# A change to a kernel

A Trainium2 kernel in raw Bass. Each change is traced through the code before it is run; then its result is given, and at the end why.

## The inputs

From the reference program:

~~~python
kernel_name = 'mk_recurrent_d1_jaxref_r8_d2e35d'
~~~

The reference program's inputs, by name, type and shape:

~~~text
L0_attn_hidden_states: float32 [8, 512, 128]
L0_attn_position_embeddings: float32 [25, 128]
L0_attn_Wq: float32 [128, 128]
L0_attn_Wk: float32 [128, 128]
L0_attn_Wv: float32 [128, 128]
L0_attn_Wpost: float32 [128, 128]
L0_attn_Wrel: float32 [128, 128]
L0_attn_per_dim_scale: float32 [16]
L0_ffn_Wqkv: float32 [6, 128, 3072]
L0_ffn_q_scale: float32 [6, 64]
L0_ffn_k_scale: float32 [6, 64]
L0_ffn_Wo: float32 [6, 1024, 128]
L0_ffn_ln_g: float32 [6, 128]
L0_ffn_ln_b: float32 [6, 128]
L0_ffn_W1: float32 [6, 128, 682]
L0_ffn_b1: float32 [6, 682]
L0_ffn_W2: float32 [6, 341, 128]
L0_ffn_b2: float32 [6, 128]
~~~

## The kernel

This version passes the check below. Parts that the changes do not touch are left out, as marked.

~~~python
import math
from contextlib import ExitStack
import numpy as np
import concourse.bass as bass
from concourse import mybir
ALU = mybir.AluOpType
ACT = mybir.ActivationFunctionType
F32 = mybir.dt.float32
BF16 = mybir.dt.bfloat16
F32R = mybir.dt.float32r
AX_X = mybir.AxisListType.X
P = 128
B, S, D = 8, 512, 128
TB = S // P
# ... lines 15 to 25 left out
DEPTH, HEADS, DH, WIN = 6, 16, 64, 32
INNER = HEADS * DH
HP = HEADS // 2
HALF = DH // 2
# ... lines 30 to 37 left out
def constants():
    c = np.zeros((P, C_END), np.float32)
# ... lines 40 to 47 left out
    c[:, C_PAIR:C_PAIR + P] = p[:, None] // DH == p[None] // DH
# ... lines 49 to 53 left out
def rotary_tables():
    f = np.float32
    half = np.arange(0, DH, 2, dtype=f)
    inv_freq = (f(1.0) / f(10000.0) ** (half / f(DH))).astype(f)
    t = np.arange(S, dtype=f)
    freqs = t[:, None] * inv_freq[None]
    base = (half + f(0.4 * DH)) / f(1.4 * DH)
# ... lines 61 to 63 left out
    sign = np.where(np.arange(P) % DH < HALF, -1.0, 1.0).astype(f)[:, None]
# ... lines 65 to 68 left out
def build(nc, t, out):
    with ExitStack() as top:
        def sb(name, shape, dt=F32, ctx=top):
            return ctx.enter_context(nc.sbuf_tensor(name, shape, dt))
        sems = []
        def sem(name, keep=False):
            s = top.enter_context(nc.semaphore(name))
            if not keep:
                sems.append(s.num)
            return s
        ps = top.enter_context(nc.psum_tensor("ps", [P, 8, 512], F32))
# ... lines 80 to 83 left out
        d_raw = sem("d_raw", keep=True)
        d_in, d_out = sem("d_in"), sem("d_out")
# ... lines 86 to 91 left out
        s_zero, s_stat, s_var, s_rs, s_xn, s_tr, s_xt = (
            sem("s_zero"), sem("s_stat"), sem("s_var"), sem("s_rs"), sem("s_xn"), sem("s_tr"), sem("s_xt"))
        with ExitStack() as ctx:
            xnat = sb("xnat", [P, B, TB, D], ctx=ctx)
            stat = sb("stat", [P, TB, 6], ctx=ctx)
# ... lines 97 to 112 left out
            with nc.Fori(0, B) as b:
                with nc.Block(no_gpsimd_drain=True) as block:
                    @block.vector
                    def _(dve):
                        for k in range(TB):
                            nc.vector.bn_stats(stat[:, k, :], xnat[:, b, k, :]).then_inc(s_stat, 1)
                        dve.wait_ge(s_stat, TB)
                        for k in range(TB):
                            nc.vector.bn_aggr(mv[:, k, :], stat[:, k, :]).then_inc(s_stat, 1)
                        dve.wait_ge(s_stat, 2 * TB)
                        nc.vector.tensor_scalar(lnv[:], mv[:, :, 1], EPS, None, ALU.add).then_inc(s_var, 1)
                        dve.wait_ge(s_rs, 1)
                        for k in range(TB):
                            nc.vector.tensor_scalar(xn[:, k, :], xnat[:, b, k, :], mv[:, k, 0:1],
                                                    rstd[:, k:k + 1], ALU.subtract, ALU.mult).then_inc(s_xn, 1)
                    @block.scalar
                    def _(act):
# ... lines 130 to 132 left out
                        nc.scalar.activation(rstd[:], lnv[:], ACT.Exp, scale=-0.5).then_inc(s_rs, 1)
                        act.wait_ge(s_tr, 1)
                        nc.scalar.copy(xT[:, b, :], ps[:, 0, :]).then_inc(s_xt, 1)
                        act.wait_ge(s_xt, 1)
                        nc.scalar.copy(cx[:, bass.ds(b * SP + CCH, S)], xT[:, b, :])
# ... lines 138 to 144 left out
        with conf:
            chunked_attention(nc, t, conf, sb, sem, clear, con, ident, ps, cx, sT)
        with ExitStack() as ctx:
            transformer(nc, t, ctx, sb, sem, clear, con, ident, ps, xT, d_raw)
        s_z, s_y, s_t4, s_o = sem("s_z"), sem("s_y"), sem("s_t4"), sem("s_o")
        with ExitStack() as ctx:
            d_s = sem("d_s")
# ... lines 152 to 157 left out
            with nc.Fori(0, B) as b:
                with nc.Block(no_gpsimd_drain=True) as block:
                    @block.sync
                    def _(sp):
# ... lines 162 to 164 left out
                        sp.wait_ge(s_o, 1)
# ... lines 166 to 171 left out
                    def _(dve):
                        dve.wait_ge(s_z, 1)
                        dve.wait_ge(d_s, 16)
                        nc.vector.tensor_tensor(y[:], srow[:], z[:], ALU.mult).then_inc(s_y, 1)
                        dve.wait_ge(s_t4, 1)
                        dve.wait_ge(d_in, 16)
                        nc.vector.tensor_tensor(orow[:], ps[:, 0, :].rearrange("p (t d) -> p t d", t=TB),
                                                xrow[:], ALU.add).then_inc(s_o, 1)
# ... lines 180 to 186 left out
def chunked_attention(nc, t, ctx0, sb, sem, clear, con, ident, ps, cx, sT):
    d_st = sem("d_st")
    d_w, s_sp, s_ws, s_wt, s_we, s_re = (
        sem("d_w"), sem("s_sp"), sem("s_ws"), sem("s_wt"), sem("s_we"), sem("s_re"))
    with ExitStack() as ctx:
# ... lines 192 to 204 left out
        with nc.Block(no_gpsimd_drain=True) as block:
# ... lines 206 to 214 left out
            def _(dve):
                dve.wait_ge(d_w, 16 * (6 + CH))
                nc.vector.scalar_tensor_tensor(out=pds[:, 1:2], in0=pds[:, 0:1], scalar=-1.0, in1=pds[:, 0:1],
                                               op0=ALU.mult, op1=ALU.min).then_inc(s_sp, 1)
# ... lines 219 to 224 left out
                nc.vector.tensor_scalar(wqs[:], wnat[:, 0, :], pds[:, 5:6], Q_SCALE,
                                        ALU.mult, ALU.mult).then_inc(s_ws, 1)
# ... lines 227 to 229 left out
                nc.vector.tensor_tensor(relE[:], relT[:].unsqueeze(1).broadcast_to([P, CH, NPOS]),
                                        con[:, C_HM:C_HM + CH].unsqueeze(2).broadcast_to([P, CH, NPOS]),
                                        ALU.mult).then_inc(s_re, 1)
# ... lines 233 to 235 left out
            def _(act):
# ... lines 237 to 241 left out
                nc.scalar.copy(wqkv[:, 0:P], ps[:, 0, 0:P]).then_inc(s_we, 1)
                nc.scalar.mul(wqkv[:, P:2 * P], ps[:, 1, 0:P], K_SCALE).then_inc(s_we, 1)
                nc.scalar.copy(wqkv[:, 2 * P:], ps[:, 2, 0:P]).then_inc(s_we, 1)
                nc.scalar.copy(wpostT[:], ps[:, 3, 0:P]).then_inc(s_we, 1)
                nc.scalar.copy(wrelT[:], ps[:, 4, 0:P]).then_inc(s_we, 1)
                nc.scalar.copy(posT[:], ps[:, 5, 0:NPOS]).then_inc(s_we, 1)
# ... lines 248 to 273 left out
        s_ct, s_pj, s_ev, s_ed, s_mul, s_red, s_sc, s_sm, s_ot, s_oe, s_wp, s_so = (
            sem("s_ct"), sem("s_pj"), sem("s_ev"), sem("s_ed"), sem("s_mul"), sem("s_red"), sem("s_sc"),
            sem("s_sm"), sem("s_ot"), sem("s_oe"), sem("s_wp"), sem("s_so"))
        s_mulp = sem("s_mulp")
        def key_product(eng, c):
            return eng.tensor_tensor(
                prod[:, c % NPR, :].rearrange("p (h k d) -> p h k d", h=CH, k=CTX),
                qb[:, c, :].rearrange("p (h d) -> p h d", h=CH).unsqueeze(2).broadcast_to([P, CH, CTX, CD]),
                kv[:, :, 0, :].rearrange("p k (h d) -> p h k d", h=CH), ALU.mult)
        def value_product(eng, c):
            return eng.tensor_tensor(
                prod[:, c % NPR, :].rearrange("p (h d k) -> p h d k", h=CH, d=CD),
                sc[:, :, c, :].unsqueeze(2).broadcast_to([P, CH, CD, CTX]),
                kv[:, :, 1, :].rearrange("p k (h d) -> p h d k", h=CH), ALU.mult)
        def on_pool(c):
            return c % 2 == 1
        with nc.Fori(0, NTILE) as n:
            with nc.Block(no_gpsimd_drain=True) as block:
                @block.scalar
                def _(act):
                    nc.scalar.copy(ct[:], cx[:, bass.ds(n * TW, CCH + TW)]).then_inc(s_ct, 1)
                    for c in range(CCH):
                        act.wait_ge(s_pj, 3 * c + 1)
                        nc.scalar.copy(qb[:, c, :], ps[:, 3 * c % 6, 0:P])
                        nc.scalar.copy(kv[:, CCH + c, :, :].rearrange("p a d -> p (a d)"),
# ... lines 299 to 304 left out
                    for g in range(3):
                        act.wait_ge(s_ot, g + 1)
                        nc.scalar.copy(obT[:, 4 * g:4 * g + 4, :], ps[:, g, :].rearrange("p (c m) -> p c m", c=4)) \
                           .then_inc(s_oe, 1)
                    for g in range(3):
                        act.wait_ge(s_wp, g + 1)
                        nc.scalar.copy(so[:].rearrange("p m c -> p c m")[:, 4 * g:4 * g + 4, :],
# ... lines 312 to 316 left out
                def _(pe):
# ... lines 318 to 330 left out
                    for g in range(3):
# ... lines 332 to 334 left out
                        last.then_inc(s_ot, 1)
# ... lines 336 to 355 left out
                def _(dve):
                    nc.vector.tensor_copy(pm[:], con[:, bass.ds(n + C_PM, 1)]).then_inc(s_mul, 1)
                    dve.wait_ge(s_mul, 1)
                    for c in range(CCH):
# ... lines 360 to 365 left out
                        nc.vector.tensor_scalar(kv[:, c, :, :].rearrange("p a d -> p (a d)"),
                                                ps[:, k + 2, 0:2 * P], pm[:], None, ALU.mult).then_inc(s_ed, 1)
# ... lines 368 to 374 left out
                        nc.vector.tensor_reduce(dst, prod[:, c % NPR, :].rearrange(view, h=CH, i=dst.shape[2]),
                                                AX_X, ALU.add).then_inc(s_red, 1)
                    for c in range(CCH):
                        if on_pool(c):
                            dve.wait_ge(s_mulp, c // 2 + 1)
                        else:
                            if c >= NPR:
                                dve.wait_ge(s_red, c - NPR + 1)
                            key_product(nc.vector, c).then_inc(s_mul, 1)
                            done += 1
                        sums(c, "p (h i d) -> p h i d", sc[:, :, c, :])
                    dve.wait_ge(s_red, CCH)
                    nc.vector.tensor_tensor(sc[:].rearrange("p h c k -> p h (c k)"),
                                            sc[:].rearrange("p h c k -> p h (c k)"),
                                            rel[:, :, 0:CCH * CTX], ALU.add).then_inc(s_sc, 1)
                    dve.wait_ge(s_sc, 3)
                    rows = sc[:].rearrange("p h c k -> p (h c) k")
                    nc.vector.tensor_reduce(sm[:], rows, AX_X, ALU.add).then_inc(s_sm, 1)
                    dve.wait_ge(s_sm, 1)
                    nc.vector.reciprocal(ri[:], sm[:]).then_inc(s_sm, 1)
                    dve.wait_ge(s_sm, 2)
                    nc.vector.tensor_tensor(rows, rows, ri[:].unsqueeze(2).broadcast_to([P, CH * CCH, CTX]),
                                            ALU.mult).then_inc(s_sc, 1)
                    dve.wait_ge(s_sc, 4)
                    for c in range(CCH):
                        if on_pool(c):
                            dve.wait_ge(s_mulp, CCH // 2 + c // 2 + 1)
                        else:
                            dve.wait_ge(s_red, CCH + c - NPR + 1)
                            value_product(nc.vector, c).then_inc(s_mul, 1)
                            done += 1
                        sums(c, "p (h i k) -> p h i k", ob[:, c, :].rearrange("p (h d) -> p h d", h=CH))
            clear()
def transformer(nc, t, ctx, sb0, sem, clear, con, ident, ps, xT, d_raw):
    def sb(name, shape, dt=F32):
        return sb0(name, shape, dt, ctx=ctx)
    raw = sb("raw", [P, 3 * INNER])
    wh, wl = sb("wh", [P, 3 * INNER], F32R), sb("wl", [P, 3 * INNER], F32R)
    sh, sl = sb("sh", [P, 2 * INNER], F32R), sb("sl", [P, 2 * INNER], F32R)
    wo = sb("wo", [P, HP, D])
    w1h, w1l = sb("w1h", [P, 2 * DI], F32R), sb("w1l", [P, 2 * DI], F32R)
    w2 = sb("w2", [P, NJ, D])
    svec = sb("svec", [P, 4])
    vec = sb("vec", [P, 2 + 2 * NJ + 1])
    V_G, V_B, V_B1, V_B2 = 0, 1, 2, 2 + 2 * NJ
    tab = sb("tab", [P, 4, S])
    maskb = sb("maskb", [P, 256], BF16)
    identb = sb("identb", [P, P], BF16)
    pairr = sb("pairr", [P, P], F32R)
    pairb = sb("pairb", [P, P], BF16)
    xh, xl = sb("xh", [P, S], F32R), sb("xl", [P, S], F32R)
    v = sb("v", [P, 2, TB, INNER])
    sq = sb("sq", [P, 2, S])
    sqlo = sb("sqlo", [P, 2, S], F32R)
    r1 = sb("r1", [P, 2, S])
    ra = sb("ra", [P, 2, S])
    rb = sb("rb", [P, 2, S])
    qn = sb("qn", [P, 2, S])
    kn = sb("kn", [P, 2, WIN + S])
    pr = sb("pr", [P, 2, S])
    stat = sb("stt", [P, 2, 3, 8])
    pt = sb("pt", [P, 2, S])
    on = sb("on", [P, S])
    oT = sb("oT", [P, HP, S])
    fx = sb("fx", [P, S])
    fc = sb("fc", [P, S])
    fq = sb("fq", [P, S])
    fr = sb("fr", [P, S])
    fh, fl = sb("fh", [P, S], F32R), sb("fl", [P, S], F32R)
    gx = sb("gx", [P, NJ, S])
    d_w, d_vs, d_ff = sem("d_lw"), sem("d_vs"), sem("d_ff")
    s_set, s_hi, s_lo = sem("s_set"), sem("t_hi"), sem("t_lo")
# ... lines 447 to 454 stand in the diff
                         "f_fl", "f_w1", "f_gx", "f_gl", "f_h", "f_w2", "f_x2"))
    A, BB, SS, S0, S1, TT, O0, O1 = range(8)
    swapped = raw[:, 0:2 * INNER].rearrange("p (h t d) -> p h t d", t=2, d=HALF)
    def shift_parts(act, dve, slot, hi, lo, s_hi, s_lo):
        if act:
            nc.scalar.copy(hi[0:64, :], xT[0:64, slot, :]).then_inc(s_hi, 1)
            nc.scalar.copy(hi[64:128, 1:], xT[64:128, slot, 0:S - 1]).then_inc(s_hi, 1)
        if dve:
            dve.wait_ge(s_hi, 2)
            nc.vector.tensor_tensor(lo[0:64, :], xT[0:64, slot, :], hi[0:64, :].bitcast(F32),
                                    ALU.subtract).then_inc(s_lo, 1)
            nc.vector.tensor_tensor(lo[64:128, 1:], xT[64:128, slot, 0:S - 1], hi[64:128, 1:].bitcast(F32),
                                    ALU.subtract).then_inc(s_lo, 1)
    clear()
    with nc.Block(no_gpsimd_drain=True) as block:
        @block.sync
        def _(sp):
            sp.dma_start(raw[:], t["L0_ffn_Wqkv"][0]).then_inc(d_raw, 16)
        @block.gpsimd
        def _(pool):
            zeros = (wo, w2, vec, v, qn, kn, pt, oT)
            for z in zeros:
# ... lines 477 to 485 stand in the diff
            nc.vector.memset(xT[:, B, :], 0.0).then_inc(s_hi, 1)
            nc.vector.tensor_copy(maskb[:], con[:, C_MASK:C_MASK + 256]).then_inc(s_hi, 1)
            nc.vector.tensor_copy(identb[:], ident).then_inc(s_hi, 1)
            nc.vector.tensor_copy(pairr[:], con[:, C_PAIR:C_PAIR + P]).then_inc(s_hi, 1)
            nc.vector.tensor_copy(pairb[:], con[:, C_PAIR:C_PAIR + P]).then_inc(s_hi, 1)
            dve.wait_ge(s_hi, 6)
    clear()
    with nc.Block(no_gpsimd_drain=True) as block:
        @block.scalar
        def _(act):
            shift_parts(act, None, 0, xh, xl, s_hi, s_lo)
        @block.vector
        def _(dve):
            shift_parts(None, dve, 0, xh, xl, s_hi, s_lo)
            dve.wait_ge(s_lo, 2)
    clear()
    def attention_weights(l):
        with nc.Block(no_gpsimd_drain=True) as block:
            @block.sync
            def _(sp):
                sp.dma_start(tab[:], t["rotary"]).then_inc(d_w, 16)
                for i, n in ((0, "L0_ffn_q_scale"), (2, "L0_ffn_k_scale")):
                    src = t[n].rearrange("l (d o) -> l d o", o=1)
                    for g in range(4):
                        own, other = (g % 2) * HALF, (1 - g % 2) * HALF
                        sp.dma_start(svec[g * HALF:(g + 1) * HALF, i:i + 1], src[l, own:own + HALF]).then_inc(d_w, 16)
                        sp.dma_start(svec[g * HALF:(g + 1) * HALF, i + 1:i + 2],
                                     src[l, other:other + HALF]).then_inc(d_w, 16)
            @block.scalar
            def _(act):
                act.wait_ge(d_raw, 16)
                nc.scalar.copy(wh[:], raw[:]).then_inc(s_hi, 1)
                for a in range(2):
                    nc.scalar.copy(sh[:].rearrange("p (h t d) -> p h t d", t=2, d=HALF)[:, :, a, :],
                                   swapped[:, :, 1 - a, :]).then_inc(s_hi, 1)
            @block.vector
            def _(dve):
                dve.wait_ge(s_hi, 1)
                nc.vector.tensor_tensor(wl[:], raw[:], wh[:].bitcast(F32), ALU.subtract).then_inc(s_lo, 1)
                dve.wait_ge(s_hi, 3)
                for a in range(2):
                    nc.vector.tensor_tensor(
                        sl[:].rearrange("p (h t d) -> p h t d", t=2, d=HALF)[:, :, a, :], swapped[:, :, 1 - a, :],
                        sh[:].bitcast(F32).rearrange("p (h t d) -> p h t d", t=2, d=HALF)[:, :, a, :],
                        ALU.subtract).then_inc(s_lo, 1)
                dve.wait_ge(d_w, 16 * 17)
                for i in range(4):
                    nc.vector.tensor_scalar(tab[:, i, :], tab[:, i, :], svec[:, i:i + 1], None,
                                            ALU.mult).then_inc(s_lo, 1)
                dve.wait_ge(s_lo, 7)
        nc.sync.sem_clear(d_raw)
        clear()
    def feed_forward_weights(l):
        w1raw = raw[:, 0:2 * DI]
        with nc.Block(no_gpsimd_drain=True) as block:
            @block.sync
            def _(sp):
                sp.dma_start(wo[:], t["L0_ffn_Wo"][l].rearrange("(a p) n -> p a n", p=P)).then_inc(d_w, 16)
                sp.dma_start(w1raw, t["L0_ffn_W1"][l]).then_inc(d_w, 16)
                for j in range(NJ):
                    sp.dma_start(w2[0:JW[j], j, :], t["L0_ffn_W2"][l, j * P:j * P + JW[j], :]).then_inc(d_w, 16)
                sp.wait_ge(d_w, 16 * (2 + NJ))
                sp.wait_ge(s_lo, 1)
                sp.dma_start(raw[:], t["L0_ffn_Wqkv"][(l + 1) % DEPTH]).then_inc(d_raw, 16)
            @block.scalar
            def _(act):
                for i, n in ((V_G, "L0_ffn_ln_g"), (V_B, "L0_ffn_ln_b"), (V_B2, "L0_ffn_b2")):
                    act.dma_start(vec[:, i:i + 1], t[n].rearrange("l (d o) -> l d o", o=1)[l]).then_inc(d_ff, 16)
                b1 = t["L0_ffn_b1"].rearrange("l (d o) -> l d o", o=1)
                for a in range(2):
                    for j in range(NJ):
                        c = V_B1 + a * NJ + j
                        o = a * DI + j * P
                        act.dma_start(vec[0:JW[j], c:c + 1], b1[l, o:o + JW[j]]).then_inc(d_ff, 16)
                act.wait_ge(d_w, 16 * (2 + NJ))
                nc.scalar.copy(w1h[:], w1raw).then_inc(s_hi, 1)
                act.wait_ge(d_ff, 16 * (3 + 2 * NJ))
            @block.vector
            def _(dve):
                dve.wait_ge(s_hi, 1)
                nc.vector.tensor_tensor(w1l[:], w1raw, w1h[:].bitcast(F32), ALU.subtract).then_inc(s_lo, 1)
        clear()
    V_AT = [(0, 0, SS), (0, 1, O0), (1, 0, SS), (2, 0, SS), (3, 0, O1), (4, 0, SS), (4, 0, O1), (5, 1, O0)]
    def round_(pb, nb, drain=False):
        full = not drain
        def live(i, lag):
            return full or i < lag
        def before(i, lag):
            return i if full else min(i, lag)
        def after(eng, s, n):
            if n > 0:
                eng.wait_ge(s, n)
        def v_chunks(i, end):
            return [j for j in range(8) if full and V_AT[j][:2] == (i, end)]
        with nc.Block(no_gpsimd_drain=True) as block:
            @block.tensor
            def _(pe):
                def three(dst, ah, al, bh, bl):
                    nc.tensor.matmul(dst, al, bh, start=True, stop=False)
                    nc.tensor.matmul(dst, ah, bl, start=False, stop=False)
                    return nc.tensor.matmul(dst, ah, bh, start=False, stop=True)
                def project(i, k):
                    after(pe, s_rot, 2 * i + k)
                    c = k * INNER + i * P
                    three(ps[:, A, :], wh[:, c:c + P], wl[:, c:c + P], xh[:], xl[:])
                    three(ps[:, BB, :], sh[:, c:c + P], sl[:, c:c + P], xh[:], xl[:]).then_inc(s_ab, 1)
                def squares(i, k):
                    pe.wait_ge(s_sl, 2 * i + k + 1)
                    after(pe, s_g, 2 * i + k)
                    nc.tensor.matmul(ps[:, SS, :], pairr[:], sqlo[:, k, :], start=True, stop=False)
                    nc.tensor.matmul(ps[:, SS, :], pairb[:], sq[:, k, :].bitcast(BF16)[:, 1::2],
                                     start=False, stop=True).then_inc(s_ssq, 1)
                def values_of(j):
                    hf, tb, bank = j // 4, j % 4, V_AT[j][2]
                    c = 2 * INNER + 512 * hf
                    three(ps[:, bank, :], xh[:, tb * P:(tb + 1) * P], xl[:, tb * P:(tb + 1) * P],
                          wh[:, c:c + 512], wl[:, c:c + 512]).then_inc(s_v, 1)
                def scores(i):
                    after(pe, s_sub, before(i, 1))
                    for e in range(2):
                        nc.tensor.matmul(ps[:, S0 + e, 0:256], identb[:], maskb[:], start=True, stop=False,
                                         skip_group_check=True)
                    pe.wait_ge(s_qkn, 2 * i + 1)
                    for e in range(2):
                        q = qn[e * DH:(e + 1) * DH, (i - 1) % 2, :]
                        k = kn[e * DH:(e + 1) * DH, (i - 1) % 2, :]
                        for wd in range(S // WIN):
                            tb, whi, wlo = wd // 4, wd // 2 % 2, wd % 2
                            strip = (tb % 2 * 2 + wlo) * WIN
                            col = (tb // 2 * 2 + whi) * 2 * WIN
                            last = nc.tensor.matmul(
                                ps[strip:strip + WIN, S0 + e, col:col + 2 * WIN], q[:, wd * WIN:(wd + 1) * WIN],
                                k[:, wd * WIN:(wd + 2) * WIN], start=False, stop=True, skip_group_check=True,
# ... lines 619 to 625 stand in the diff
                                                   pr[:, i % 2, m * P:(m + 1) * P], ident)
                    last.then_inc(s_pt, 1)
                def values(i):
                    after(pe, s_ptev, i)
                    after(pe, s_oev, i)
                    if full and i in (3, 7):
                        pe.wait_ge(s_vev, i + 1)
                        pe.wait_ge(d_vs, 32 if i == 3 else 64)
                    filled = {1: ((s_vev, 2), ()), 3: ((s_x1, 1), (s_vev, 5)), 4: ((s_fe, 1), (s_vev, 7)),
                              5: ((s_gx, 1), (s_gx, 3)), 6: ((s_vev, 8), (s_h, 2)), 7: ((s_h, 3), ())}
                    hp = (i - 3) % HP
                    for whi in range(2):
                        if full and i in filled and filled[i][whi]:
                            pe.wait_ge(*filled[i][whi])
                        for tb in range(TB):
                            for wlo in range(2):
                                for e in range(2):
                                    strip = (tb % 2 * 2 + wlo) * WIN
                                    c = (e * 2 + tb // 2) * P + strip
                                    o = (tb // 2) * P + e * DH
                                    hh = 2 * hp + e
                                    last = nc.tensor.matmul(
                                        ps[strip:strip + WIN, O0 + whi, o:o + DH],
                                        pt[whi * DH:(whi + 1) * DH, (i - 1) % 2, c:c + WIN],
                                        v[whi * DH:(whi + 1) * DH, 1 - wlo, tb, hh * DH:(hh + 1) * DH],
                                        start=True, stop=True, skip_group_check=True,
                                        tile_position=(whi * DH, strip))
                    last.then_inc(s_o, 1)
# ... lines 654 to 659 stand in the diff
                def up(a, j, bank):
                    c = a * DI + j * P
                    three(ps[0:JW[j], bank, :], w1h[:, c:c + JW[j]], w1l[:, c:c + JW[j]], fh[:], fl[:]) \
                        .then_inc(s_w1, 1)
                def middle(i):
                    after(pe, s_oev, before(i, 3))
                    if full:
                        after(pe, s_g, 2 * i)
                    for j in v_chunks(i, 0):
                        values_of(j)
                    if i == 3:
                        pe.wait_ge(s_fx, 2)
                        nc.tensor.matmul(ps[:, SS, :], con[:, C_MEAN:C_MEAN + P], fx[:], start=True,
                                         stop=True).then_inc(s_mean, 1)
                    if i == 5:
                        pe.wait_ge(s_fc, 1)
                        up(1, 1, SS)
                        up(1, 2, O1)
                    if i == 6:
                        pe.wait_ge(s_gx, 3)
                        up(0, 0, SS)
                        up(0, 1, O1)
                    if i == 7:
                        pe.wait_ge(s_h, 3)
                        for j in range(NJ):
                            last = nc.tensor.matmul(ps[:, SS, :], w2[0:JW[j], j, :], gx[0:JW[j], j, :],
                                                    start=(j == 0), stop=(j == NJ - 1))
                        last.then_inc(s_w2, 1)
                def end(i):
                    for j in v_chunks(i, 1):
                        values_of(j)
                    if i == 2:
                        pe.wait_ge(s_otev, 2)
                        for p in range(HP):
                            if p == HP - 1:
                                pe.wait_ge(s_otev, 3)
                            last = nc.tensor.matmul(ps[:, O0, :], wo[:, p, :], oT[:, p, :], start=(p == 0),
                                                    stop=(p == HP - 1))
                        last.then_inc(s_wo, 1)
                    if i == 3:
                        pe.wait_ge(s_fq, 1)
                        nc.tensor.matmul(ps[:, O0, :], con[:, C_MEAN:C_MEAN + P], fq[:], start=True,
                                         stop=True).then_inc(s_var, 1)
                    if i == 4:
                        pe.wait_ge(s_fe, 1)
                        pe.wait_ge(s_fh, 1)
                        pe.wait_ge(s_fl, 1)
                        up(1, 0, O0)
                    if i == 6:
                        pe.wait_ge(s_gx, 1)
                        up(0, 2, O0)
                for i in range(HP):
                    if full:
                        project(i, 0)
                    middle(i)
                    if live(i, 3):
                        values(i)
                    if full:
                        project(i, 1)
                    if live(i, 2):
                        turn_probs(i)
                    if full:
                        pe.wait_ge(*((s_vev, 1), (s_vev, 3), (s_vev, 4), (s_fc, 1), (s_vev, 6), (s_gx, 2), (s_h, 1),
                                     (s_x2, 1))[i])
                        squares(i, 0)
                    if live(i, 1):
                        scores(i)
                    if full:
                        squares(i, 1)
                    if live(i, 3):
                        turn_out(i)
                    end(i)
            @block.scalar
            def _(act):
                nc.scalar.preload_act_table_set(LN_EXP)
                def square(i, k):
                    act.wait_ge(s_ab, 2 * i + k + 1)
                    after(act, s_ssq, 2 * i + k - 1)
                    nc.scalar.activation(sq[:, k, :], ps[:, A, :], ACT.Square).then_inc(s_sq, 1)
                def inverse_norm(i, k):
                    n = 2 * i + 1 if k else 2 * i + 2
                    after(act, s_g, n - 1)
                    nc.scalar.activation(r1[:, k, :], r1[:, k, :], ACT.Ln, scale=RN * RN).then_inc(s_ln, 1)
                    act.wait_ge(s_ln, n)
                    nc.scalar.activation(r1[:, k, :], r1[:, k, :], ACT.Exp, scale=-0.5).then_inc(s_r, 1)
                def values_read(j):
                    act.wait_ge(s_v, j + 1)
                    if j == 4:
                        act.wait_ge(s_o, 3)
                    hf, tb = j // 4, j % 4
                    nc.scalar.copy(v[:, 0, tb, hf * 512:(hf + 1) * 512], ps[:, V_AT[j][2], :]).then_inc(s_vev, 1)
                def gate(j, bank, function=ACT.Gelu):
                    m = JW[j]
                    act.wait_ge(s_w1, j + 1)
                    nc.scalar.activation(gx[0:m, j, :], ps[0:m, bank, :], function,
                                         bias=vec[0:m, V_B1 + NJ + j:V_B1 + NJ + j + 1]).then_inc(s_gx, 1)
                for i in range(HP):
                    if full:
                        square(i, 0)
                    if live(i, 2):
                        after(act, s_sub, i)
                        nc.scalar.activation(pr[:, i % 2, :], pr[:, i % 2, :], ACT.Exp).then_inc(s_exp, 1)
                    for j in v_chunks(i, 0):
                        values_read(j)
                    if i == 5:
                        act.wait_ge(s_gx, 1)
                        nc.scalar.activation(gx[:, 0, :], gx[:, 0, :], ACT.Gelu).then_inc(s_gl, 1)
                        gate(1, SS)
                        gate(2, O1)
                        nc.scalar.preload_act_table_set(LN_EXP)
                    if live(i, 1):
                        inverse_norm(i, 1)
                    if i == 4:
                        act.wait_ge(s_fe, 1)
# ... lines 774 to 784 stand in the diff
                    if full:
                        square(i, 1)
                    if live(i, 2):
                        act.wait_ge(s_pt, i + 1)
                        after(act, s_o, before(i, 3))
                        nc.scalar.copy(pt[:, i % 2, :], ps[:, TT, :]).then_inc(s_ptev, 1)
                    if i == HP - 1 and full:
                        act.wait_ge(s_ab, 2 * HP)
                        shift_parts(act, None, nb, xh, xl, s_xh, None)
                    if i == 4:
                        act.wait_ge(s_fn, 2)
                        nc.scalar.copy(fh[:], fc[:]).then_inc(s_fh, 1)
                    if full:
                        inverse_norm(i, 0)
                    if live(i, 3):
                        act.wait_ge(s_ot, i + 1)
                        nc.scalar.copy(oT_view(oT, (i - 3) % HP),
                                       ps[:, TT, :].rearrange("p (wh t2 t1 s) -> p wh t2 t1 s", wh=2, t2=2, t1=2)) \
                           .then_inc(s_otev, 1)
                    for j in v_chunks(i, 1):
                        values_read(j)
                    if i == 4:
                        gate(0, O0, ACT.Identity)
            @block.gpsimd
            def _(pool):
                def rotate(i, k):
                    n = 2 * i + k
                    pool.wait_ge(s_rot, n + 1)
                    after(pool, s_S, i)
                    dst = kn[:, i % 2, WIN:] if k else qn[:, i % 2, :]
                    nc.gpsimd.tensor_tensor(dst, ra[:, k, :], rb[:, k, :], ALU.add).then_inc(s_add, 1)
                def normalise(i, k):
                    dst = kn[:, (i - 1) % 2, WIN:] if k else qn[:, i % 2, :]
                    after(pool, s_add, 2 * i if k else 2 * i + 1)
# ... lines 819 to 836 stand in the diff
            @block.sync
            def _(sp):
                for hf in range(2 if full else 0):
                    c = slice(512 * hf, 512 * hf + 512)
                    sp.wait_ge(s_vev, 4 * hf + 4)
                    if hf:
                        sp.wait_ge(s_o, 3)
                    sp.dma_start(v[WIN:P, 1, :, c], v[0:P - WIN, 0, :, c]).then_inc(d_vs, 16)
                    sp.dma_start(v[0:WIN, 1, 1:TB, c], v[P - WIN:P, 0, 0:TB - 1, c]).then_inc(d_vs, 16)
                if full:
# ... lines 847 to 861 stand in the diff
                    nc.vector.tensor_scalar(r1[:, k, :], ps[:, SS, :], 1e-24, None, ALU.max).then_inc(s_g, 1)
                def subtract_max(i):
                    b = (i - 1) % 2
                    dve.wait_ge(s_S, i + 1)
                    s4 = ps[:, S0:S1 + 1, 0:256].rearrange("p e (g k) -> p e g k", g=4)
                    after(dve, s_pt, before(i, 2))
                    nc.vector.tensor_reduce(stat[:, b, 0, :].rearrange("p (e g) -> p e g", e=2), s4, AX_X,
                                            ALU.max).then_inc(s_m, 1)
                    dve.wait_ge(s_m, i + 1)
# ... lines 871 to 883 stand in the diff
                    dve.wait_ge(s_gx, NJ)
                    dve.wait_ge(s_w1, NJ + j + 1)
                    nc.vector.scalar_tensor_tensor(out=gx[0:m, j, :], in0=ps[0:m, bank, :],
                                                   scalar=vec[0:m, V_B1 + j:V_B1 + j + 1], in1=gx[0:m, j, :],
# ... lines 888 to 895 stand in the diff
                        dve.wait_ge(s_mean, 1)
                        nc.vector.tensor_tensor(fc[:], fx[:], ps[:, SS, :], ALU.subtract).then_inc(s_fc, 1)
                    if i == 4:
                        dve.wait_ge(s_fr, 2)
                        nc.vector.tensor_tensor(fc[:], fc[:], fr[:], ALU.mult).then_inc(s_fn, 1)
# ... lines 901 to 918 stand in the diff
                    if full:
                        guard(i, 1)
                    if live(i, 1):
                        subtract_max(i)
                    if i == HP - 1 and full:
                        shift_parts(None, dve, nb, xh, xl, s_xh, s_xh)
                    if i == 2:
                        dve.wait_ge(s_wo, 1)
                        nc.vector.tensor_tensor(xT[:, pb, :], ps[:, O0, :], xT[:, pb, :], ALU.add).then_inc(s_x1, 1)
                        dve.wait_ge(s_x1, 1)
                        nc.vector.tensor_copy(fx[0:64, :], xT[0:64, pb, :]).then_inc(s_fx, 1)
                        nc.vector.tensor_copy(fx[64:128, 1:], xT[64:128, pb, 0:S - 1]).then_inc(s_fx, 1)
                    if i == 3:
                        dve.wait_ge(s_var, 1)
                        nc.vector.tensor_scalar(fr[:], ps[:, O0, :], EPS, None, ALU.add).then_inc(s_fe, 1)
                    if i == 6:
                        gated(2, O0)
                if full:
                    dve.wait_ge(s_xh, 4)
                dve.wait_ge(s_x2, 1)
        clear()
    with nc.Fori(0, DEPTH) as l:
        attention_weights(l)
        round_(B - 1 + ((B - l) >> 3), 1)
        feed_forward_weights(l)
        with nc.Fori(1, B) as b:
            round_(b - 1, (b + 1) % B)
    round_(B - 1, None, drain=True)
def oT_view(oT, i):
    return oT[:, i, :].rearrange("p (t2 t1 wh s) -> p wh t2 t1 s", t2=2, t1=2, wh=2)
_INS = ['L0_attn_hidden_states', 'L0_attn_position_embeddings', 'L0_attn_Wq', 'L0_attn_Wk', 'L0_attn_Wv',
        'L0_attn_Wpost', 'L0_attn_Wrel', 'L0_attn_per_dim_scale', 'L0_ffn_Wqkv', 'L0_ffn_q_scale',
        'L0_ffn_k_scale', 'L0_ffn_Wo', 'L0_ffn_ln_g', 'L0_ffn_ln_b', 'L0_ffn_W1', 'L0_ffn_b1', 'L0_ffn_W2',
        'L0_ffn_b2']
def kernel(**inputs):
    import concourse.bacc as bacc
    from concourse.bass_utils import run_bass_kernel_spmd
    nc = bacc.Bacc("TRN2", target_bir_lowering=False, num_devices=1)
    arrays, args = {}, {}
    given = {**inputs, "consts": constants(), "rotary": rotary_tables()}
    for name in _INS + ["consts", "rotary"]:
        a = np.ascontiguousarray(given[name])
        arrays[f"in_{name}"] = a
        args[name] = nc.dram_tensor(f"in_{name}", a.shape, mybir.dt.from_np(a.dtype), kind="ExternalInput").ap()
    out = nc.dram_tensor("out_0", (B, S, D), F32, kind="ExternalOutput").ap()
    build(nc, args, out)
    r = run_bass_kernel_spmd(nc, [arrays], core_ids=[0])
    return r.results[0]["out_0"]
~~~

## The check

Each version is built for the chip and then run in the instruction-level simulator with its race detector on. The run must end, and the outputs must be finite and agree with the reference within bounds. A version can fail by a data race, a semaphore race, a deadlock, NaN or inf, wrong values, a read of memory that it has not written, or a refusal by the build. The simulator fills memory that was never written with NaN and refuses most reads of bytes that still belong to an earlier tile. The race detector takes semaphore waits and drains, with what follows from them, as order. Queue order serves between TensorE's matmuls and transposes, except in the row-tile case below; on another engine it does not order a compute instruction's write after an earlier compute instruction's read, whatever the distance. It also counts as data races, when nothing orders them, two engines on one PSUM bank and 32-partition quadrant, reads included; two matmuls from different row tiles of one tiling mode into one bank and quadrant; and two Pool instructions in which different Q7 cores both read or both write the same 16 partitions, the cores being counted from each operand's start partition. A wait on an engine's compute instruction covers its earlier compute instructions. Most reads of SBUF or PSUM bytes last written under another tensor's name are refused, padding included.

## Change 1, to the kernel above

~~~diff
--- before.py
+++ after.py
@@ -447,8 +447,8 @@
     (s_xh, s_v, s_vev, s_ab, s_sq, s_sl, s_rot, s_g, s_ssq, s_r, s_ln, s_add, s_qkn) = (
         sem(x) for x in ("t_xh", "t_v", "t_vev", "t_ab", "t_sq", "t_sl", "t_rot", "t_g", "t_ssq", "t_r", "t_ln",
                          "t_add", "t_qkn"))
-    (s_S, s_m, s_sub, s_exp, s_rs, s_ri, s_pn, s_pt, s_ptev, s_o, s_oev, s_ot, s_otev) = (
-        sem(x) for x in ("t_S", "t_m", "t_sub", "t_exp", "t_rs", "t_ri", "t_pn", "t_pt", "t_ptev", "t_o", "t_oev",
+    (s_S, s_m, s_sub, s_exp, s_rs, s_ri, s_pt, s_ptev, s_o, s_oev, s_ot, s_otev) = (
+        sem(x) for x in ("t_S", "t_m", "t_sub", "t_exp", "t_rs", "t_ri", "t_pt", "t_ptev", "t_o", "t_oev",
                          "t_ot", "t_otev"))
     (s_wo, s_x1, s_fx, s_mean, s_fc, s_fq, s_var, s_fe, s_fr, s_fn, s_fh, s_fl, s_w1, s_gx, s_gl, s_h, s_w2, s_x2) = (
         sem(x) for x in ("f_wo", "f_x1", "f_fx", "f_mean", "f_fc", "f_fq", "f_var", "f_fe", "f_fr", "f_fn", "f_fh",
@@ -477,9 +477,9 @@
                 nc.gpsimd.memset(z[:], 0.0).then_inc(s_set, 1)
             for z in (w1h, w1l, xh, xl):
                 nc.gpsimd.memset(z[:].bitcast(F32), 0.0).then_inc(s_set, 1)
-            for z in (pr, r1):
+            for z in (pr, r1, stat):
                 nc.gpsimd.memset(z[:], 1.0).then_inc(s_set, 1)
-            pool.wait_ge(s_set, len(zeros) + 6)
+            pool.wait_ge(s_set, len(zeros) + 7)
         @block.vector
         def _(dve):
             nc.vector.memset(fx[:], 0.0).then_inc(s_hi, 1)
@@ -619,7 +619,7 @@
                                 tile_position=(e * DH, strip))
                     last.then_inc(s_S, 1)
                 def turn_probs(i):
-                    pe.wait_ge(s_pn, i + 1)
+                    pe.wait_ge(s_exp, i + 1)
                     after(pe, s_otev, i)
                     for m in range(4):
                         last = nc.tensor.transpose(ps[:, TT, m * P:(m + 1) * P],
@@ -654,6 +654,7 @@
                 def turn_out(i):
                     pe.wait_ge(s_oev, i + 1)
                     pe.wait_ge(s_ptev, before(i + 1, 2))
+                    after(pe, s_otev, i)
                     for m in range(4):
                         last = nc.tensor.transpose(ps[:, TT, m * P:(m + 1) * P], on[:, m * P:(m + 1) * P], ident)
                     last.then_inc(s_ot, 1)
@@ -774,11 +775,6 @@
                         nc.scalar.activation(fr[:], fr[:], ACT.Ln).then_inc(s_fr, 1)
                         act.wait_ge(s_fr, 1)
                         nc.scalar.activation(fr[:], fr[:], ACT.Exp, scale=-0.5).then_inc(s_fr, 1)
-                    if live(i, 3):
-                        act.wait_ge(s_o, i + 1)
-                        after(act, s_ot, i)
-                        nc.scalar.copy(on[:].rearrange("p (w c) -> p w c", w=2), ps[:, O0:O1 + 1, 0:256]) \
-                            .then_inc(s_oev, 1)
                     if i == 3:
                         act.wait_ge(s_fc, 1)
                         nc.scalar.activation(fq[:], fc[:], ACT.Square).then_inc(s_fq, 1)
@@ -819,18 +815,12 @@
                     pool.wait_ge(s_r, 2 * i + 1 if k else 2 * i + 2)
                     nc.gpsimd.tensor_tensor(dst, dst, r1[:, k, :], ALU.mult).then_inc(s_qkn, 1)
                 for i in range(HP):
-                    if live(i, 2):
-                        pool.wait_ge(s_ri, i + 1)
-                        p3 = pr[:, i % 2, :].rearrange("p (g k) -> p g k", g=8)
-                        nc.gpsimd.tensor_tensor(p3, p3, stat[:, i % 2, 2, :].unsqueeze(2)
-                                                .broadcast_to([P, 8, 64]), ALU.mult).then_inc(s_pn, 1)
                     if live(i, 1):
                         normalise(i, 1)
                     if full:
                         rotate(i, 0)
                         normalise(i, 0)
                         rotate(i, 1)
-                pool.wait_ge(s_pn, HP if full else 2)
                 pool.wait_ge(s_qkn, 2 * HP if full else 1)
                 if full:
                     pool.wait_ge(s_add, 2 * HP)
@@ -847,15 +837,15 @@
                     sp.wait_ge(d_vs, 64)
             @block.vector
             def _(dve):
-                def lower_squares(i, k):
+                def rotary(i, k):
+                    after(dve, s_add, 2 * i + k - 1)
+                    dve.wait_ge(s_ab, 2 * i + k + 1)
+                    nc.vector.tensor_tensor(rb[:, k, :], ps[:, BB, :], tab[:, 2 * k + 1, :], ALU.mult)
                     dve.wait_ge(s_sq, 2 * i + k + 1)
+                    nc.vector.tensor_tensor(ra[:, k, :], ps[:, A, :], tab[:, 2 * k, :], ALU.mult).then_inc(s_rot, 1)
                     after(dve, s_ssq, 2 * i + k - 1)
                     nc.vector.tensor_tensor(sqlo[:, k, :], sq[:, k, :], sq[:, k, :].bitcast(BF16)[:, 1::2],
                                             ALU.subtract).then_inc(s_sl, 1)
-                def rotary(i, k):
-                    after(dve, s_add, 2 * i + k - 1)
-                    nc.vector.tensor_tensor(rb[:, k, :], ps[:, BB, :], tab[:, 2 * k + 1, :], ALU.mult)
-                    nc.vector.tensor_tensor(ra[:, k, :], ps[:, A, :], tab[:, 2 * k, :], ALU.mult).then_inc(s_rot, 1)
                 def guard(i, k):
                     dve.wait_ge(s_ssq, 2 * i + k + 1)
                     after(dve, s_qkn, 2 * i + k)
@@ -871,13 +861,24 @@
                     nc.vector.tensor_tensor(pr[:, b, :].rearrange("p (e g k) -> p e g k", e=2, g=4), s4,
                                             stat[:, b, 0, :].rearrange("p (e g) -> p e g", e=2).unsqueeze(3)
                                             .broadcast_to([P, 2, 4, 64]), ALU.subtract).then_inc(s_sub, 1)
+                def outputs(i):
+                    dve.wait_ge(s_o, i + 1)
+                    after(dve, s_ri, i)
+                    after(dve, s_ot, i)
+                    nc.vector.tensor_tensor(
+                        on[:].rearrange("p (w g d) -> p w g d", w=2, g=4),
+                        ps[:, O0:O1 + 1, 0:256].rearrange("p w (g d) -> p w g d", g=4),
+                        stat[:, (i - 1) % 2, 2, :].rearrange("p (w g) -> p w g", w=2).unsqueeze(3)
+                        .broadcast_to([P, 2, 4, DH]), ALU.mult).then_inc(s_oev, 1)
                 def row_sums(i):
                     b = i % 2
                     dve.wait_ge(s_exp, i + 1)
                     nc.vector.tensor_reduce(stat[:, b, 1, :], pr[:, b, :].rearrange("p (g k) -> p g k", g=8),
                                             AX_X, ALU.add).then_inc(s_rs, 1)
                     dve.wait_ge(s_rs, i + 1)
-                    nc.vector.reciprocal(stat[:, b, 2, :], stat[:, b, 1, :]).then_inc(s_ri, 1)
+                    nc.vector.reciprocal(
+                        stat[:, b, 2, :].rearrange("p (w t e) -> p e t w", w=2, t=2),
+                        stat[:, b, 1, :].rearrange("p (e t w) -> p e t w", e=2, t=2)).then_inc(s_ri, 1)
                 def gated(j, bank):
                     m = JW[j]
                     dve.wait_ge(s_gl, 1)
@@ -888,8 +889,12 @@
                                                    op0=ALU.add, op1=ALU.mult).then_inc(s_h, 1)
                 for i in range(HP):
                     if full:
-                        lower_squares(i, 0)
                         rotary(i, 0)
+                    if i == 6:
+                        gated(0, SS)
+                        gated(1, O1)
+                    if live(i, 3):
+                        outputs(i)
                     if live(i, 2):
                         row_sums(i)
                     if i == 3:
@@ -901,18 +906,14 @@
                         dve.wait_ge(s_fn, 1)
                         nc.vector.tensor_scalar(fc[:], fc[:], vec[:, V_G:V_G + 1], vec[:, V_B:V_B + 1],
                                                 ALU.mult, ALU.add).then_inc(s_fn, 1)
-                    if i == 6:
-                        gated(0, SS)
-                        gated(1, O1)
                     if i == 7:
                         dve.wait_ge(s_w2, 1)
                         nc.vector.scalar_tensor_tensor(out=xT[:, pb, :], in0=ps[:, SS, :],
                                                        scalar=vec[:, V_B2:V_B2 + 1], in1=xT[:, pb, :],
                                                        op0=ALU.add, op1=ALU.add).then_inc(s_x2, 1)
                     if full:
-                        lower_squares(i, 1)
+                        rotary(i, 1)
                         guard(i, 0)
-                        rotary(i, 1)
                     if i == 4:
                         dve.wait_ge(s_fh, 1)
                         nc.vector.tensor_tensor(fl[:], fc[:], fh[:].bitcast(F32), ALU.subtract).then_inc(s_fl, 1)
~~~

### Trace

1. Hunks in order.
- Semaphores: `s_pn` is dropped.
- Setup: `stat` joins the 1.0 memsets and the Pool wait becomes `len(zeros) + 7`.
- `turn_probs`: waits on `s_exp` instead of `s_pn`.
- `turn_out`: adds `after(pe, s_otev, i)`.
- ACT: the copy of banks O0/O1 into `on` is removed, with its waits on `s_o` and `s_ot`.
- Pool: the normalisation of `pr` is removed, with its waits on `s_ri` and `s_pn`.
- DVE: `lower_squares` is merged into `rotary`; `outputs(i)` is new and multiplies O0/O1 by `stat[...,2,:]` into `on`; the reciprocal writes permuted.
- DVE order: at i=6 `gated(0)` and `gated(1)` move before `outputs`, and `rotary(i,1)` moves before `guard(i,0)`.

2. Memset count. `zeros` has 8 entries, then 4, then 3, giving 15 increments; the wait is 8+7=15. All of `stat`, [P,2,3,8], is written under its own name, so the first `outputs(0)`, which reads slot (-1)%2=1, finds 1.0.

3. Is the deferred scale the right head pair's? `values(i)` reads `pt[:, (i-1)%2]`, filled by the copy in trip i-1 from `pr[(i-1)%2]`. `row_sums(i-1)` writes `stat[:, (i-1)%2, 2]`, and `outputs(i)` reads that slot. For i=0 the slot is 1, written by `row_sums(7)` of the round before. In the drain, i=2 reads slot 1 from `row_sums(1)`. The indices agree.

4. Is the permutation right? Scores place group g = e*4 + t2*2 + whi (from `col`, with bank e), so slot 1 is (e t w). Outputs go to bank whi, column t2*128 + e*64, so slot 2 must be (w t e). The reciprocal pairs `(w t e) -> e t w` with `(e t w) -> e t w`. Partition `strip` uses the same formula in `scores` and `values`. Scaling the product by the reciprocal of the row sum equals scaling the probabilities. The values match.

5. Legality. `outputs` has three free dims (2,4,64), one PSUM input and one SBUF scale broadcast; DVE may read both. The reciprocal has three free dims, all SBUF, start partition 0. `on` gets 2*256=512 columns, and `values` writes all 256 columns of each bank on four strips. No unwritten bytes enter.

6. Is `stat` slot 2 ordered? Read after write: `after(dve, s_ri, i)` waits for reciprocal i-1. Write after read: `outputs(i-1)` reads slot (i-2)%2, and reciprocal i writes the same slot. Between them `row_sums(i-1)` runs `dve.wait_ge(s_rs, i)` on a reduce issued after `outputs(i-1)`, and a wait on an engine's compute instruction covers its earlier compute instructions. Ordered.

7. Is `on` ordered? `turn_out(i-1)` reads it; `after(dve, s_ot, i)` holds `outputs(i)`. `turn_out(i)` waits `s_oev, i + 1`. Both sides are held.

8. Bank O0/O1 with DVE as reader. The Trainium skill's PSUM page makes even two reads of one bank and quadrant by different engines collide, so ACT reads of these banks must be apart from `outputs`. Chunk 1 (O0) is read before `s_vev` 2, awaited by `values(1)`. Chunk 4 (O1): `s_vev` 5 before `values(3)`. Chunk 6: `s_vev` 7 before `values(4)`. Gate 0 on O0: `s_gx` 1 before `values(5)`; gate 2 on O1: `s_gx` 3. Chunk 7: `s_vev` 8 before `values(6)`. `outputs` waits `s_o, i + 1`, behind each. Later PE writes come after `s_oev`: `middle(i)` waits `before(i,3)` and `end(i)` follows `turn_out(i)`. No collision remains there.

9. Bank A and BB. `rb` reads BB after `s_ab`; `ra` reads A only after `s_sq`, so ACT's square has finished. `project` waits `s_rot`, which covers `ra`, the earlier `rb`, and through `s_sq` the square. Meanwhile ACT may read A while DVE reads BB: different banks. `sqlo` is written after `s_ssq` 2i+k-1, that is `squares(i-1,k)`. `sq` is overwritten by `square(i+1,k)` only after `s_ssq` 2i+k+1, and that matmul waited on `s_sl`.

10. Bank TT. ACT's lost waits used to imply an order for `turn_out`. In full trips `turn_probs(i)` already waits `s_otev` i. In the drain at i=2 there is no `turn_probs`; the added line waits `s_otev` 2, which follows the TT copy of trip 1.

11. `pr` without the Pool multiply. `row_sums(i)` and the transposes both read after `s_exp` i+1. `subtract_max(i+1)` overwrites `pr[i%2]` after `s_pt` i+1, and its own engine's reduce i is covered by `s_rs` i+1. `pt[i%2]` is overwritten after `s_o` i, so `values(i-1)` has read it. Held.

12. Other orders lost with ACT's and Pool's waits. The write of `v` half 1 has its own `s_o` 3. `oT[0]` in trip 3 is written after `s_ot` 4; MATMULs complete in program order per the TensorE page, so the `wo` product of `end(2)` is finished. Pool's `rotate` keeps `s_rot` and `s_S`; `normalise` keeps `s_add` and `s_r`.

13. Deadlock, steady trip i. DVE `outputs(i)` needs `values(i)`, which needs `s_ptev` i and `s_oev` i, both from trip i-1. `project(i,1)` follows `values(i)` and needs `s_rot` 2i+1, given before `outputs`. `rotary(i,1)` needs `s_sq` 2i+2 from ACT's second square, `s_add` 2i from trip i-1 and `s_ssq` 2i from `squares(i-1,1)`. None needs `guard(i,0)` of the same trip: `inverse_norm(i,0)` comes after square(i,1) on ACT.

14. Special trips. i=3: ACT waits `s_fc`, which DVE gives after `row_sums(3)`; `s_mean` comes from `middle(3)`, and `s_exp` 4 precedes on ACT. i=4: DVE waits `s_fr` 2, ACT having `s_fe` from the end of trip 3; `fh` needs `s_fn` 2, before `rotary(4,1)`. i=6: `values(6)` upper half waits `s_h` 2; had `outputs(6)` stood before the gated pair this would cycle, but the pair was moved ahead, and its products come from `middle(6)`. i=7: `s_w2` needs `s_h` 3 from `gated(2, O0)` at the end of trip 6. The chain advances.

15. Drain trips. i=0: `outputs(0)`, `row_sums(0)`, `subtract_max(0)`; i=1: `exp` after `s_sub` 1, `row_sums(1)`; i=2: `outputs(2)` with `s_ri` 2. Pool ends on `s_qkn` 1. All counts are reachable.

16. Semaphore clear. The last `s_ri` increment (8) has no direct wait in a full round, but DVE's final `dve.wait_ge(s_x2, 1)` is on an instruction after it. Last `s_oev` is awaited by `turn_out`. The body of `clear()` is left out and its call sites are unchanged.

17. Weighing. No fault was found. The riskiest access is DVE's new read of O0/O1 with `stat`, closed by `dve.wait_ge(s_o, i + 1)`, the `filled` waits and the `s_rs` wait between trips. The forecast is a pass.

Verdict before the run: it passes the check (chance of passing: 90 in 100).

### Result

The version passed the check.

## Why change 1 passed

A near version failed with a data race:

~~~text
PsumBankConflict: PSUM bank conflict (core 0): PE WRITE(ps) and the earlier Activation READ(ps) both use PSUM bank 5, partitions 0-31, and nothing orders them: the earlier instruction is Activation instruction #4550 and engine PE is only synchronized with Activation instructions through #4549.
Prior Instruction I-4486 : ACT TensorCopy wait:S[t_ot]>=2 out=[dt.float32@oT_set+3072:[[4096, 128], [64, 2], [128, 4], [1, 64]]] in=[dt.float32@ps_set+2560:[[4096, 128], [1, 512]]]  update:S[t_otev]++1
[cut]
~~~

From that version to this one:

~~~diff
--- before.py
+++ after.py
@@ -655,4 +655,5 @@
                     pe.wait_ge(s_oev, i + 1)
                     pe.wait_ge(s_ptev, before(i + 1, 2))
+                    after(pe, s_otev, i)
                     for m in range(4):
                         last = nc.tensor.transpose(ps[:, TT, m * P:(m + 1) * P], on[:, m * P:(m + 1) * P], ident)
~~~

The easiest break is bank TT, index 5, in the drain. In the kernel before the change, ACT's copy into `on` gave `s_oev`. That copy stood behind the previous trip's oT copy on ACT, so `pe.wait_ge(s_oev, i + 1)` in `turn_out` also covered that read of TT.

The change moves the increment to DVE's `outputs`, and this cover is gone. In full rounds `turn_probs(i)` still waits `after(pe, s_otev, i)`. In the drain `live(2, 2)` is false while `live(2, 3)` is true, so trip 2 runs `turn_out` without `turn_probs`. The added `after(pe, s_otev, i)` there waits for 2, the increment of trip 1's copy.

The near version lacks just that line. Its message names the ACT read: `ps_set+2560` is 5*512, bank 5; `oT_set+3072` is slot 6, (1-3)%8; the wait is `S[t_ot]>=2`, trip 1. PE was synchronized through #4549, one instruction short, likely the `pt` copy covered by `s_ptev` 2. The PE writer is not printed; it is likely the drain's `turn_out(2)`.

The deciding rule is in the check and the Trainium skill's PSUM page: two engines on one bank and quadrant must be ordered. The pass settles nothing about the chip; no chip run is shown.

The trace in hindsight. The forecast was right. Step 10 decided it: it found the drain trip without `turn_probs` and the added wait for 2. One phrase there is false: "ACT's lost waits used to imply an order". What ordered PE was the removed copy's increment, `.then_inc(s_oev, 1)` on ACT, issued after trip 1's oT copy. Step 17 chose O0/O1 as the riskiest access; the near version's run shows that TT broke without its line. The pass agrees with the deadlock traces of steps 13 to 15. Step 16 left the body of `clear()` unseen.

To carry over. When a semaphore's increment moves to another engine, list what the old engine's earlier instructions gained from that wait, and check each in the drain trips, where a neighbouring block holding the same wait may be skipped.
